# A change to a kernel

A Trainium2 kernel in raw Bass. Each change is traced through the code before it is run; then its result is given, and at the end why.

## The inputs

From the reference program:

~~~python
kernel_name = 'mk_macaron_d1_jaxref_r8_01b902'
~~~

The reference program's inputs, by name, type and shape:

~~~text
L0_attn_x: float32 [1, 1024, 256]
L0_attn_ln1_g: float32 [256]
L0_attn_ln1_b: float32 [256]
L0_attn_ln2_g: float32 [256]
L0_attn_ln2_b: float32 [256]
L0_attn_tm_g: float32 [256]
L0_attn_tm_b: float32 [256]
L0_attn_time_decay: float32 [256]
L0_attn_time_first: float32 [256]
L0_attn_Wk: float32 [256, 256]
L0_attn_Wv: float32 [256, 256]
L0_attn_Wr: float32 [256, 256]
L0_attn_Wo: float32 [256, 256]
L0_attn_bo: float32 [256]
L0_attn_cm_g: float32 [256]
L0_attn_cm_b: float32 [256]
L0_attn_Wck: float32 [256, 1024]
L0_attn_Wcv: float32 [1024, 256]
L0_attn_Wcr: float32 [256, 256]
L0_ffn_norm1_w: float32 [256]
L0_ffn_norm2_w: float32 [256]
L0_ffn_wq: float32 [256, 2048]
L0_ffn_wk: float32 [256, 512]
L0_ffn_wv: float32 [256, 512]
L0_ffn_wo: float32 [2048, 256]
L0_ffn_gate_w: float32 [256, 8]
L0_ffn_w1: float32 [8, 256, 512]
L0_ffn_w3: float32 [8, 256, 512]
L0_ffn_w2: float32 [8, 512, 256]
~~~

## The kernel

This version passes the check below. Parts that the changes do not touch are left out, as marked.

~~~python
from contextlib import ExitStack
import numpy as np
import concourse.bass as bass
from concourse import mybir
F32 = mybir.dt.float32
F32R = mybir.dt.float32r
BF16 = mybir.dt.bfloat16
F16 = mybir.dt.float16
I32 = mybir.dt.int32
U32 = mybir.dt.uint32
ALU = mybir.AluOpType
ACT = mybir.ActivationFunctionType
AX = mybir.AxisListType
P = 128
T, D = 1024, 256
NT, DC = T // P, D // P
HEADS, KVH, HD = 16, 4, 128
REP = HEADS // KVH
E, F = 8, 512
# ... lines 20 to 22 left out
RI = 1024
IC = RI // P
HALF = 512
# ... lines 26 to 46 left out
def group_order(more, opening=False, carry=False):
# ... lines 48 to 50 left out
    blocks = [("kk", 1, DUE["q1"] - DUE["q1_each"])] if opening else []
# ... lines 52 to 67 left out
    for i in range(NT + (EARLY if more else 0)):
# ... lines 69 to 76 left out
        if i >= NT:
            continue
# ... lines 79 to 96 left out
    for n, (w, k, at) in enumerate(blocks):
        before = [(what, *blocks[n - 1][:2]) for what in ("project", "crossed", "straight", "rotated")] if n else [None] * 4
        two = [(what, *blocks[n - 2][:2]) for what in ("rotated",)] if n > 1 else [None]
        free = {"kk": None, "q1": None, "q0": ("scores", 3, REP - 1), "k": ("scores", NT - 1, REP - 1)}[w]
        add("PE", ("project", w, k), 1.39, at, before[0], free, ("w_split", 0, 0) if w in ("q0", "k") else None)
        add("ACT", ("crossed", w, k), 1.22, at, ("project", w, k), before[1], two[0])
        add("DVE", ("straight", w, k), 0.6, at, ("crossed", w, k), before[2])
        add("Pool", ("rotated", w, k), 5.34, at, ("crossed", w, k), ("straight", w, k), before[3])
        if (w, k) == ("q1", REP - 1) and more:
            add("Pool", ("w_split", 0, 0), 5.4, at + 0.1, ("project", w, k), ("rotated", w, k))
# ... lines 107 to 121 left out
    for step, before in later:
        steps[step][3].append(before)
    leaves = {"scores": ["exp"], "project": ["straight"], "v": ["v_low"]}
    free_at = dict.fromkeys(("PE", "ACT", "DVE", "Pool"), 0.0)
    done, orders, slots = {}, {e: [] for e in free_at}, []
    while len(done) < len(steps):
        best = None
        for step, (engine, us, at, before) in steps.items():
            if step in done or any(x not in done for x in before):
                continue
            start = max([free_at[engine]] + [done[x] + (HOP if steps[x][0] != engine else 0.07 * (engine != "PE")) for x in before])
            if step[0] in leaves and len(slots) >= 2:
                user = slots[-2]
                left = [(what, *user[1:]) for what in leaves[user[0]]]
                if any(x not in done for x in left):
                    continue
# ... lines 138 to 141 left out
        _, start, step = best
        engine, us, _, _ = steps[step]
# ... lines 144 to 149 left out
def scores_at(i):
    w = (i + 1) * P
    if w <= HALF:
        return 0, [(0, w)]
    if w - HALF > P:
        return 0, [(0, HALF), (HALF, w)]
    return HALF - w // 2, [(0, w // 2), (w // 2, w)]
DUE = {"q1": 0.52, "q1_each": 0.55, "q0": 12.79, "q0_each": -0.87, "scores": -0.1, "max": 3.51, "exp": -10.28,
       "turn": 0.18, "high": -18.47, "low": 9.71, "values": 14.03, "attn_high": 10.81, "attn_low": 8.77, "out": 2.86,
       "added": -8.89, "project": 0.44, "crossed": 3.72, "straight": -8.98, "rotated": -8.26}
SLACK = {"PE": 0.08, "ACT": 0.49, "DVE": 0, "Pool": 0.19}
def slot_users(order):
    found, n, last = {}, 0, [None, None]
    for step in order["PE"]:
        if step[0] in ("scores", "project") or step == ("v", NT - 1, 0):
            found[step] = (n % 2, last[n % 2])
            last[n % 2] = step
            n += 1
# ... lines 168 to 175 stand in the diff
    for n in range(blocks):
        pe += [("late_turn", t, 0) for t in range(NT // 2, NT)] if n == 4 else []
        pe += [("project", *_first[n])]
        pe += [("v", n - 1, 0)] if n in (1, 2) else []
    pe += [("v", 2, 0)]
    for k in range(REP):
# ... lines 182 to 204 stand in the diff
C_TOKEN = C_SLOT + NS * E
C_CHOICE = C_TOKEN + NT
C_SPARE = C_CHOICE + TOPK * NT
C_PLACE = C_SPARE + NS
C_LEFT = C_PLACE + P
# ... lines 210 to 212 left out
def constants():
    inv = (1.0 / THETA ** (np.arange(0, HD, 2, dtype=np.float32) / np.float32(HD))).astype(np.float32)
    ang = np.arange(T, dtype=np.float32)[None, :] * inv[:, None]
    cos, sin = np.cos(ang).astype(np.float32), np.sin(ang).astype(np.float32)
    rope = np.concatenate([np.concatenate([cos, cos]), np.concatenate([-sin, sin])], axis=1)
# ... lines 218 to 220 left out
    before = (r[:, None] < r[None, :]).astype(np.float32) / P
# ... lines 222 to 233 left out
    return {
        "c_rope": np.ascontiguousarray(rope, np.float32),
# ... lines 236 to 238 left out
def macaron(nc, a, out, scratch):
    rows_dram, sum_dram = scratch
    sums = [sum_dram, out.rearrange("a t d -> (a t) d")]
    with ExitStack() as ctx:
        def sb(name, shape, dt=F32, c=ctx):
            return c.enter_context(nc.sbuf_tensor(name, shape, dt))
        def sem(name):
            return ctx.enter_context(nc.semaphore(name))
        ps = ctx.enter_context(nc.psum_tensor("ps", [P, 8, 512], F32))
        h = sb("h", [P, NT, D])
        rope = sb("rope", [P, 2, T])
# ... lines 250 to 296 left out
        half = sb("half", [P, 8])
        with ExitStack() as phase:
            tokT = sb("tokT", [P, 2, DC, T], F32R, c=phase)
            keysT = sb("keysT", [P, 2, T], F32R, c=phase)
            values = sb("values", [P, 2, NT, KVH * HD], F32R, c=phase)
            queriesT = sb("queriesT", [P, 2, REP, T], F32R, c=phase)
            straight = sb("straight", [P, 2, HALF], c=phase)
            crossed = sb("crossed", [P, 2, HALF], c=phase)
            probsT = sb("probsT", [P, 3, 2, REP * P], F32R, c=phase)
            attnT = sb("attnT", [P, 2, 2, REP * P], F32R, c=phase)
            w_in = sb("w_in", [P, DC, REP * HD + HD], c=phase)
            with ExitStack() as routing_phase:
                hT = sb("hT", [P, NT, DC, P], c=routing_phase)
            w_qkv = sb("w_qkv", [P, 2, DC, REP * HD + HD], F32R, c=phase)
            wo_in = sb("wo_in", [P, REP, D], c=phase)
            w_o = [None, None]
            with ExitStack() as opening_phase:
                w_v = sb("w_v", [P, 2, DC, KVH * HD], F32R, c=opening_phase)
            w_o[1] = sb("w_o_odd", [P, 2, REP, D], F32R, c=phase)
            w_o[0] = sb("w_o_even", [P, 2, REP, D], F32R, c=phase)
        wv_in = straight
# ... lines 318 to 387 left out
        S = {}
# ... lines 389 to 425 left out
        class Group:
# ... lines 427 to 439 left out
            def terms(self, block):
                n = self.qk[block]
                if self.first:
                    return straight4[:, n % 4, :], crossed4[n % 4]
                r = self.qk0 - len(_first) * (self.gg // KVH + 1) + n
                return straight[:, r % 2, :], crossed[:, r % 2, :]
            def qk_n(self, block):
                return self.qk0 + self.qk[block]
# ... lines 448 to 454 left out
        block = ctx.enter_context(nc.Block())
        @block.sync
        def _(sp):
# ... lines 458 to 469 left out
            def attention_weights(f):
                def load(g, first=False):
                    gg = f * KVH + g
                    sp.dma_start(w_in[:, :, 0:REP * HD], wq_d[:, :, bass.ds(g, 1), :]).then_inc(S["qkv_in"], 16)
                    sp.dma_start(w_in[:, :, REP * HD:], wk_d[:, :, bass.ds(g, 1), :]).then_inc(S["qkv_in"], 16)
                    if first:
# ... lines 476 to 480 left out
                        sp.dma_start(rope[:, :, 0:HALF], rope_dram[:, :, 0:HALF]).then_inc(S["rope_in"], 16)
                    if g == 0:
                        sp.dma_start(wv_in[:], wv_d).then_inc(S["wv_in"], 16)
                    if first:
                        sp.dma_start(rope[:, :, HALF:], rope_dram[:, :, HALF:]).then_inc(S["rope_late"], 16)
                        load_constants()
                    sp.dma_start(wo_in[:], wo_d[:, bass.ds(g, 1), :, :]).then_inc(S["wo_in"], 16)
                if f == 0:
# ... lines 489 to 491 left out
                    for dst in sums:
                        sp.dma_start(dst[T:T + P], given[0:P]).then_inc(S["spare_in"], 16)
# ... lines 494 to 500 left out
                for g in range(1, KVH):
                    sp.wait_ge(S["w_split"], 2 * (f * KVH + g))
                    sp.wait_ge(S["wo_split"], 2 * (f * KVH + g))
                    load(g)
            def mixing_weights():
# ... lines 506 to 518 left out
                for n in range(2):
                    half = slice(n * IC // 2, (n + 1) * IC // 2)
                    sp.wait_ge(S["ys_ready"], 2 * T // P + 3 + n)
                    sp.dma_start(Wcv[:, half], cv_dram[:, half]).then_inc(S["cv_in"], 16)
            def moe(f):
                sp.wait_ge(S["projected_qk"], 10 * KVH * (f + 1))
                load_expert(0)
                sp.wait_ge(S["scores_ready"], SOFT * KVH * (f + 1))
                for e in (1, 5, 6, 7):
                    load_expert(e)
                sp.wait_ge(S["pv_done"], NT * KVH * (f + 1))
# ... lines 530 to 535 left out
            def load_sums(f):
                sp.wait_ge(S["added"], 16 * SC * (f + 1))
                for n in range(NT // 2):
                    pair = slice(2 * n, 2 * n + 2)
# ... lines 540 to 546 left out
            for n in range(NT // 2):
                pair = slice(2 * n, 2 * n + 2)
# ... lines 549 to 555 left out
        @block.gpsimd
        def _(pool):
            def split(g_n, dst, src, arrived, need, signal):
                pool.wait_ge(S[arrived], need * (g_n + 1))
                one = ones[:, 0:1].rearrange("p (a b) -> p a b", a=1).broadcast_to([P, src.shape[1], src.shape[2]])
                pool.tensor_tensor(dst[:, 0], src, one, ALU.mult).then_inc(S[signal], 1)
                pool.wait_ge(S[signal], 2 * g_n + 1)
                pool.tensor_tensor(dst[:, 1], src, dst[:, 0].bitcast(F32), ALU.subtract).then_inc(S[signal], 1)
            def group(f, g, order):
                grp = Group(f, g, order)
                for what, i, k in order["Pool"]:
                    if what == "wo_split":
                        continue
                    if what == "w_split":
                        pool.wait_ge(S["projected_qk"], grp.qk_n(("q1", REP - 1)) + 1)
                        split(grp.gg + 1, w_qkv, w_in[:], "qkv_in", 32, "w_split")
# ... lines 572 to 589 stand in the diff
                    pool.wait_ge(S["rotated"], 3 * r + 1)
                    pool.wait_ge(S["straight_ready"], n + 1)
                    pool.tensor_tensor(dst[:, 0], direct, across, ALU.add).then_inc(S["rotated"], 1)
                    pool.wait_ge(S["rotated"], 3 * r + 2)
                    pool.tensor_tensor(direct, direct, across, ALU.add).then_inc(S["rotated"], 1)
                    pool.wait_ge(S["rotated"], 3 * r + 3)
                    pool.tensor_tensor(dst[:, 1], direct, dst[:, 0].bitcast(F32), ALU.subtract).then_inc(S["qk_ready"], 1)
                if order is SECOND or order is ORDERS[True]:
                    if g:
                        pool.wait_ge(S["out_ps"], 2 * NT * grp.gg)
                    else:
                        pool.wait_ge(S["v_done_ps"], NT * (f + 1))
                    split(grp.gg + 1, w_o[(grp.gg + 1) % 2], wo_in[:], "wo_in", 16, "wo_split")
            def add_halves(f):
# ... lines 604 to 610 left out
                for t in range(NT):
                    pool.wait_ge(S["out_added"], REP * (NT * KVH * f + NT * (KVH - 1) + t + 1))
                    if t == 4:
                        pool.wait_ge(S["halves_in"], 16 * (NT * f + 4))
                    pool.tensor_tensor(halves[:, t % 4, :], h[:, t, :], half[:, 0:1].broadcast_to([P, D]), ALU.mult
                                       ).then_inc(S["halved"], 1)
                    pool.wait_ge(S["halved"], NT * f + t + 1)
# ... lines 618 to 641 stand in the diff
                for g in range(1, KVH - 1):
                    group(f, g, ORDERS[True])
                group(f, KVH - 1, ORDERS[False])
                add_halves(f)
            def gather(f, tau):
# ... lines 647 to 659 left out
            def moe(f):
# ... lines 661 to 664 left out
                pool.wait_ge(S["row_ready"], f + 1)
                for tau in range(SC + 1):
                    if tau + 2 < NS:
                        gather(f, tau + 2)
                    if tau == 1:
# ... lines 670 to 683 stand in the diff
        def _(act):
            n_std = [0]
            def sqrt(k=1):
                n_std[0] += 1
                act.wait_ge(S["var_ready"], n_std[0])
                act.activation(std[:, 0:k, :], var[:, 0:k, :], ACT.Sqrt).then_inc(S["std_ready"], 1)
            def group(f, g, order):
                grp = Group(f, g, order)
                gg = grp.gg
                for what, i, k in order["ACT"]:
                    if what == "crossed":
                        n, (_, across), s = grp.qk_n((i, k)), grp.terms((i, k)), grp.slot(("project", i, k))
                        scale = SCALE if i in ("k", "kk") else 1.0
                        act.wait_ge(S["projected_qk"], n + 1)
                        if order is FIRST and grp.qk[i, k] >= 4:
                            act.wait_ge(S["qk_sum"], len(_first) * f + grp.qk[i, k] - 3)
                        elif order is FIRST and grp.qk[i, k] == 3 and f:
                            act.wait_ge(S["saved"], 16)
                        elif order is SECOND and grp.qk[i, k] == 0:
                            act.wait_ge(S["qk_ready"], n)
                        elif order is not FIRST:
                            act.wait_ge(S["qk_ready"], n - 1)
                        act.activation(across[0:64, :], ps[64:128, 2 * s, :], ACT.Copy, scale=scale)
                        act.activation(across[64:128, :], ps[0:64, 2 * s, :], ACT.Copy, scale=scale
                                       ).then_inc(S["cross_ready"], 1)
                    if what == "qk_high":
                        (direct, _), (_, _, dst) = grp.terms((i, k)), qk_place(i, k)
                        act.wait_ge(S["qk_sum"], len(_first) * f + grp.qk[i, k] + 1)
                        act.activation(dst[:, 0], direct, ACT.Copy).then_inc(S["qk_high"], 1)
# ... lines 713 to 715 left out
                    if what == "late_y":
                        take_y(f, i)
                    if what == "late_high":
                        token_high(f, 1, i)
                    if what == "v_high":
                        act.wait_ge(S["v_done_ps"], NT * f + i + 1)
                        act.activation(values[:, 0, i, :], ps[:, grp.v_bank(i), :], ACT.Copy).then_inc(S["v_high"], 1)
                    if what == "exp":
                        n, w, slot_n = softmax_n(gg, i, k), (i % NT + 1) * P, grp.slot(("scores", i, k))
                        m, r = (i % 2) * REP + k, (i % 4) * REP + k
                        at, _ = scores_at(i % NT)
                        if order is FIRST and f:
# ... lines 728 to 743 left out
            def first_weights(f):
                block = slice(0, REP * HD + HD * f)
                act.wait_ge(S["qkv_in"], 32 * (KVH * f + 1))
                act.activation(w_qkv[:, 0, :, block], w_in[:, :, block], ACT.Copy).then_inc(S["w_split"], 1)
            def first_key_weights():
                act.wait_ge(S["qkv_in"], 32)
                act.activation(w_qkv[:, 0, :, REP * HD:], w_in[:, :, REP * HD:], ACT.Copy).then_inc(S["first_key"], 1)
            def value_weights(f):
                act.wait_ge(S["wv_in"], 16 * (f + 1))
                act.activation(w_v[:, 0], wv_in[:], ACT.Copy).then_inc(S["wv_high"], 1)
            def stream_sqrt(half):
                n_std[0] += 1
                cols4 = slice(4 * half, 4 * half + 4)
# ... lines 757 to 762 left out
            def token_high(f, half, c):
                act.wait_ge(S["n1_in"], 16)
                act.wait_ge(S["turned"], NT * f + 4 * half + 4)
                act.activation(tokT[:, 0, c, half * HALF:(half + 1) * HALF], ps[:, 2 * c + half, :], ACT.Copy,
                               scale=cols[:, c, N1:N1 + 1]).then_inc(S["tokT_high"], 1)
            def stream_start(f):
                for t in range(0 if f else Y_DVE, NT // 2):
                    take_y(f, t)
                if f == 0:
                    first_weights(f)
                for c in range(DC):
                    token_high(f, 0, c)
                value_weights(f)
            def attention(f):
                group(f, 0, FIRST)
                group(f, 0, SECOND)
                for g in range(1, KVH - 1):
                    group(f, g, ORDERS[True])
                group(f, KVH - 1, ORDERS[False])
            def split_up(f, tau, k, e):
# ... lines 783 to 785 left out
                block = slice(k * DC * F, (k + 1) * DC * F)
                act.activation(parts13[:, par, 0, block], experts[:, bass.ds(e, 1), block], ACT.Copy
# ... lines 788 to 911 left out
            def high(half):
                for c in range(DC):
                    place = slice(1 + half * HALF, 1 + (half + 1) * HALF)
                    act.wait_ge(S["xT_done"], DC * half + c + 1)
                    act.activation(xT_high[:, c, place], xT[:, c, place], ACT.Copy).then_inc(S["xT_high"], 1)
            def squares(th):
                for ic in range(IC + 1):
                    n = th * IC + ic
                    if ic < IC:
                        act.wait_ge(S["ck_done"], n + 1)
                        if n >= 4:
                            act.wait_ge(S["kT_ready"], n - 3)
# ... lines 924 to 937 left out
            def rwkv():
                decays(6, NT)
                act.wait_ge(S["small_in"], 16 * 4)
                act.activation(cr_high[:], Wcr[:], ACT.Copy).then_inc(S["wk_high"], 1)
                for n in range(NT // 2):
                    act.wait_ge(S["x_sum"], n + 1)
                    act.activation(x[:, 2 * n:2 * n + 2, :].rearrange("p t d -> p (t d)"), ps[:, X_BANK[n], :], ACT.Copy
                                   ).then_inc(S["x_ready"], 1)
                act.wait_ge(S["xT_edge"], 1)
                act.activation(xT_high[:, :, 0:1], xT[:, :, 0:1], ACT.Copy).then_inc(S["xT_high"], 1)
                deviations(OUTER, 0, 2)
                outer(0)
                deviations(FIRST_NORM, 0)
                for n in range(2):
                    split_cv(n)
                deviations(OUTER, 1, 2)
                first_norm(0)
                take(0)
                deviations(FIRST_NORM, 1)
                mix_shifted(0)
                first_norm(1)
                take(1)
                mix_shifted(1)
                gates(0)
                gates(1)
                outer(1)
                gates(2)
                gates(3)
                deviations(INNER, 0)
                deviations(LAST_NORM, 0)
                last_norm(0)
                deviations(INNER, 1)
                high(0)
                squares(0)
                for n in range(4):
                    receptance(n)
                deviations(LAST_NORM, 1)
                last_norm(1)
                high(1)
                first_weights(1)
                squares(1)
                for n in range(4, NT):
                    receptance(n)
                stream_sqrt(0)
                stream_start(1)
# ... lines 983 to 987 left out
            rwkv()
            attention(1)
            moe(1)
        @block.vector
        def _(dve):
# ... lines 993 to 999 left out
            def stream_norms(half):
                n_std[0] += 1
                cols4 = slice(4 * half, 4 * half + 4)
                for t in range(4 * half, 4 * half + 4):
                    last = dve.bn_aggr(meanvar[:, t, :], stats[:, t, :])
                link(last)
                link(dve.tensor_scalar(var[:, 0, cols4], meanvar[:, cols4, 1], EPS, None, ALU.add))
                link(dve.reciprocal(std[:, 0, cols4], var[:, 0, cols4]))
                link(dve.tensor_tensor(var[:, 1, cols4], meanvar[:, cols4, 1], std[:, 0, cols4], ALU.mult))
                dve.tensor_scalar(var[:, 1, cols4], var[:, 1, cols4], EPS, None, ALU.add).then_inc(S["var_ready"], 1)
                return n_std[0]
            def scales(half, n):
                cols4 = slice(4 * half, 4 * half + 4)
                dve.wait_ge(S["std_ready"], n)
                link(dve.reciprocal(rstd[:, :, cols4], std[:, :, cols4]))
                link(dve.tensor_tensor(std[:, 0, cols4], rstd[:, 0, cols4], rstd[:, 1, cols4], ALU.mult))
                dve.scalar_tensor_tensor(out=std[:, 1, cols4], in0=meanvar[:, cols4, 0], scalar=-1.0, in1=std[:, 0, cols4],
                                         op0=ALU.mult, op1=ALU.mult).then_inc(S["scales_ready"], 1)
            def take_h(t):
                dve.tensor_scalar(h[:, t, :], x[:, t, :], meanvar[:, t, 0:1], rstd[:, 0, t:t + 1],
                                  ALU.subtract, ALU.mult).then_inc(S["h_ready"], 1)
            def token_low(f, half, c):
                place = slice(half * HALF, (half + 1) * HALF)
                dve.wait_ge(S["n1_in"], 16)
                dve.wait_ge(S["tokT_high"], 4 * f + 2 * half + c + 1)
# ... lines 1025 to 1030 stand in the diff
            link(dve.memset(ones16[:], 1.0 / P))
            def attention(f):
                if f == 0:
                    dve.wait_ge(S["x_in"], 16)
                    for t in range(NT // 2):
                        last = dve.bn_stats(stats[:, t, :], x[:, t, :])
                    link(last)
                    scales(0, stream_norms(0))
                    for t in range(Y_DVE):
                        dve.tensor_scalar(y[:, t, :], x[:, t, :], meanvar[:, t, 0:1], std[:, 0, t:t + 1],
                                          ALU.subtract, ALU.mult).then_inc(S["y_dve"], 1)
                    dve.wait_ge(S["first_key"], 1)
                    dve.tensor_tensor(w_qkv[:, 1, :, REP * HD:], w_in[:, :, REP * HD:], w_qkv[:, 0, :, REP * HD:].bitcast(F32),
                                      ALU.subtract).then_inc(S["first_key"], 1)
                    for t in range(NT // 2):
                        take_h(t)
                    for c in range(DC):
                        token_low(f, 0, c)
                    dve.wait_ge(S["x_in_last"], 16)
# ... lines 1050 to 1055 stand in the diff
                    link(dve.tensor_copy(causal[:, T - P:T], square[:, 1, :]))
                    dve.wait_ge(S["rope_in"], 16)
                group(f, 0, FIRST)
                if f == 0:
                    dve.wait_ge(S["rope_late"], 16)
                group(f, 0, SECOND)
# ... lines 1062 to 1068 left out
                for g in range(1, KVH - 1):
                    group(f, g, ORDERS[True])
                group(f, KVH - 1, ORDERS[False])
                dve.wait_ge(S["out_added"], REP * NT * KVH * (f + 1))
            def group(f, g, order):
                grp = Group(f, g, order)
                gg = grp.gg
                for what, i, k in order["DVE"]:
                    if what == "straight":
                        n, (direct, _), s = grp.qk_n((i, k)), grp.terms((i, k)), grp.slot(("project", i, k))
                        _, half, _ = qk_place(i, k)
                        dve.wait_ge(S["cross_ready"], n + 1)
                        if order is FIRST and grp.qk[i, k] >= 4:
                            dve.wait_ge(S["qk_ready"], n - 3)
                        dve.scalar_tensor_tensor(out=direct, in0=ps[:, 2 * s, :],
# ... lines 1084 to 1089 stand in the diff
                        dve.wait_ge(S["straight_ready"], n + 1)
                        dve.tensor_tensor(direct, direct, across, ALU.add).then_inc(S["qk_sum"], 1)
# ... lines 1092 to 1098 stand in the diff
                        scales(1, late[0])
                    if what == "late_h":
                        take_h(i)
                    if what == "late_low":
                        token_low(f, 1, i)
                    if what == "v_low":
                        dve.wait_ge(S["v_high"], NT * f + i + 1)
                        dve.tensor_tensor(values[:, 1, i, :], ps[:, grp.v_bank(i), :], values[:, 0, i, :].bitcast(F32), ALU.subtract
                                          ).then_inc(S["v_low"], 1)
                    if what == "max":
                        s, w, m = 2 * grp.slot(("scores", i, k)), (i % NT + 1) * P, (i % 2) * REP + k
                        dve.wait_ge(S["scores_ready"], softmax_n(gg, i, k) + 1)
                        at, _ = scores_at(i % NT)
# ... lines 1112 to 1115 left out
                    if what == "low":
                        m = turns_before(i) + k
                        dve.wait_ge(S["probsT_high"], TURNS * gg + m + 1)
                        dve.tensor_tensor(probsT[:, m % 3, 1, :], ps[:, 4 + m % 2, :], probsT[:, m % 3, 0, :].bitcast(F32),
                                          ALU.subtract).then_inc(S["probsT_low"], 1)
                    if what == "attn_low":
                        m = (i % 4) * REP
                        dve.wait_ge(S["attnT_high"], NT * gg + i + 1)
                        dve.tensor_tensor(attnT[:, i % 2, 1, :], ps[:, 6 + i % 2, :], attnT[:, i % 2, 0, :].bitcast(F32),
                                          ALU.subtract).then_inc(S["attnT_low"], 1)
                        dve.reciprocal(rowinv[:, m:m + REP], rowsum[:, m:m + REP]).then_inc(S["rowinv_ready"], 1)
                    if what == "added":
# ... lines 1128 to 1136 left out
                        if k == 1 and order is ORDERS[False] and i >= 0:
                            dve.wait_ge(S["out_added"], REP * (NT * gg + i + 1))
                            dve.scalar_tensor_tensor(out=w_in[:, 0, 0:D], in0=h[:, i, :], scalar=1.0 / D, in1=h[:, i, :],
                                                     op0=ALU.mult, op1=ALU.mult, accum_out=var[:, 1, i:i + 1]
                                                     ).then_inc(S["squared"], 1)
            def route(f):
# ... lines 1143 to 1160 left out
                link(dve.tensor_tensor(key[:], top[:, 1, :], top[:, 0, :], ALU.subtract))
# ... lines 1162 to 1180 left out
                link(dve.scalar_tensor_tensor(out=placef[:], in0=tilef[:], scalar=ROUND, in1=slotf[:],
                                              op0=ALU.subtract, op1=ALU.subtract))
# ... lines 1183 to 1218 left out
            def split_up(f, tau, k, e):
                par, block = tau % 2, slice(k * DC * F, (k + 1) * DC * F)
                dve.wait_ge(S["w13_high"], 2 * (NS * f + tau) + k + 1)
                dve.tensor_tensor(parts13[:, par, 1, block], experts[:, bass.ds(e, 1), block],
                                  parts13[:, par, 0, block].bitcast(F32), ALU.subtract).then_inc(S["w13_low"], 1)
            def take_xs(f, tau):
                par = tau % 2
                dve.wait_ge(S["xsT_high"], DC * (NS * f + tau + 1))
                for c in range(DC):
                    dve.scalar_tensor_tensor(
                        out=xsT[:, par, 1, c, :], in0=ps[:, 4 + par, c * P:(c + 1) * P], scalar=cols[:, c, N2:N2 + 1],
                        in1=xsT[:, par, 0, c, :].bitcast(F32), op0=ALU.mult, op1=ALU.subtract).then_inc(S["xsT_ready"], 1)
# ... lines 1231 to 1239 left out
            def ys_low(f, tau):
                dve.wait_ge(S["ys_ready"], NS * f + tau + 1)
                dve.scalar_tensor_tensor(
                    out=ys_parts[:, tau - SC, 1, :], in0=ps[:, 7, 0:D], scalar=slot_wts[:, tau:tau + 1],
                    in1=ys_parts[:, tau - SC, 0, :].bitcast(F32), op0=ALU.mult, op1=ALU.subtract).then_inc(S["ys_low"], 1)
# ... lines 1245 to 1360 left out
            def low(half):
# ... lines 1362 to 1366 left out
                for c in range(DC):
                    dve.wait_ge(S["xT_high"], 1 + DC * half + c + 1)
                    dve.tensor_tensor(xT_low[:, c, place], xT[:, c, place], xT_high[:, c, place].bitcast(F32), ALU.subtract
                                      ).then_inc(S["xT_low"], 1)
            def squares(th):
                for ic in range(IC + 1):
                    n = th * IC + ic
                    if ic < IC:
                        dve.wait_ge(S["ck_relu"], n + 1)
                        dve.tensor_tensor(relu[:, n % 4, :], relu[:, n % 4, :], relu[:, n % 4, :], ALU.mult).then_inc(S["ck_sq"], 1)
                    if ic:
                        n -= 1
                        dve.wait_ge(S["kT_high"], n + 1)
                        dve.tensor_tensor(kT_low[:, ic - 1, :], relu[:, n % 4, :], kT_high[:, ic - 1, :].bitcast(F32), ALU.subtract
                                          ).then_inc(S["kT_ready"], 1)
            def gated_value(n):
                dve.wait_ge(S["cr_sig"], n + 1)
                dve.wait_ge(S["cv_done"], n + 1)
                link(dve.tensor_tensor(rg[:, n % 4, 0:D], rg[:, n % 4, 0:D], ps[:, 4 + n % 4, 0:D], ALU.mult))
                dve.tensor_tensor(x[:, n, :], x[:, n, :], rg[:, n % 4, 0:D], ALU.add).then_inc(S["cv_used"], 1)
                dve.wait_ge(S["cv_used"], n + 1)
                return dve.bn_stats(stats[:, n, :], x[:, n, :])
            def rwkv():
# ... lines 1390 to 1475 left out
                gated_value(0)
                gated_value(1)
                low(1)
                gated_value(2)
                add_h(2)
# ... lines 1481 to 1493 stand in the diff
            attention(0)
            moe(0)
            rwkv()
            attention(1)
            moe(1)
        @block.tensor
        def _(pe):
            def spin(n, bank=4):
                for _ in range(n):
# ... lines 1503 to 1511 left out
            def attention(f):
# ... lines 1513 to 1520 left out
                group(f, 0, FIRST)
                group(f, 0, SECOND)
                for g in range(1, KVH - 1):
                    group(f, g, ORDERS[True])
                group(f, KVH - 1, ORDERS[False])
            def products(dst, lhsT, rhs, start, stop):
                pe.matmul(dst, lhsT[0], rhs[0], start=start, stop=False)
                pe.matmul(dst, lhsT[1], rhs[0], start=False, stop=False)
                return pe.matmul(dst, lhsT[0], rhs[1], start=False, stop=stop)
            def parts(tensor, *index):
                index += (slice(None),) * (len(tensor.shape) - 2 - len(index))
                return [tensor[(slice(None), part) + index] for part in range(2)]
            def group(f, g, order):
                grp = Group(f, g, order)
                gg = grp.gg
                every = slice(None)
                for step in order["PE"]:
                    what, i, k = step
                    if step in grp.users:
                        (s, user), of = grp.users[step], grp
                        if user is None and order is not FIRST:
                            of = Group(f, 0, FIRST) if g == 0 else Group(f, g - 1, SECOND if g == 1 else ORDERS[True])
# ... lines 1543 to 1547 left out
                        elif user is not None:
                            pe.wait_ge(S["straight_ready"], of.qk_n(user[1:]) + 1)
                    if what == "late_turn":
                        turn_tokens(f, i)
                    if what == "v":
                        if i == 0:
                            pe.wait_ge(S["wv_low"], f + 1)
# ... lines 1555 to 1560 left out
                        for c in range(DC):
                            last = products(ps[:, grp.v_bank(i), :], parts(tokT, c, slice(i * P, (i + 1) * P)), parts(w_v, c),
                                            c == 0, c == DC - 1)
                        last.then_inc(S["v_done_ps"], 1)
                    if what == "project":
                        if order is FIRST and i == "k" and f == 0:
                            pe.wait_ge(S["first_key"], 2)
                        else:
                            pe.wait_ge(S["w_split"], 2 * (gg + (1 if i in ("q1", "kk") or order is FIRST else 2)))
                        col, half, _ = qk_place(i, k)
                        for c in range(DC):
                            last = products(ps[:, 2 * s, :], parts(w_qkv, c, slice(col, col + HD)),
                                            parts(tokT, c, slice(half * HALF, (half + 1) * HALF)), c == 0, c == DC - 1)
                        last.then_inc(S["projected_qk"], 1)
                    if what == "scores":
                        if order is FIRST and i == 0:
                            pe.wait_ge(S["qk_ready"], 10 * gg + k + 2)
                        elif i % NT == 0 and k == 0 and order is not FIRST:
                            pe.wait_ge(S["qk_ready"], 10 * (gg + i // NT) + 5)
                        if i == 4:
                            pe.wait_ge(S["qk_ready"], 10 * gg + 6 + k + 1)
# ... lines 1582 to 1585 left out
                        q = parts(queriesT, k, slice(i * P, (i + 1) * P))
                        at, cuts = scores_at(i)
                        pair = ps[:, 2 * s:2 * s + 2, :].rearrange("p b n -> p (b n)")
                        for n, (lo, hi) in enumerate(cuts):
                            last = products(pair[:, at + lo:at + hi], q, parts(keysT, slice(lo, hi)), True, True)
# ... lines 1591 to 1653 left out
            def up(f, tau):
                par = tau % 2
                for k in range(2):
                    pe.wait_ge(S["w13_low"], 2 * (NS * f + tau) + k + 1)
                    for c in range(DC):
                        if k == 0:
                            pe.wait_ge(S["xsT_ready"], DC * (NS * f + tau) + c + 1)
                        block = slice((k * DC + c) * F, (k * DC + c + 1) * F)
# ... lines 1662 to 1775 left out
            def squares_in(th):
# ... lines 1777 to 1789 left out
                for t in range(4):
                    n = th * 4 + t
                    pe.wait_ge(S["ck_relu"], th * IC + 4 + t + 1)
# ... lines 1793 to 1797 left out
            def value(n):
                pe.wait_ge(S["kT_ready"], IC * (n // 4 + 1))
# ... lines 1800 to 1806 left out
            def rwkv():
                pe.wait_ge(S["dec_done"], NT)
                for t in range(NT):
                    last = pe.matmul(ps[:, 7, 0:D], ones[:], decT[:, t, :], start=(t == 0), stop=(t == NT - 1))
                last.then_inc(S["decsum_ps"], 1)
                spin(SPINS[3], 6)
                turn_half(0)
                decayed(0)
                decayed(1).then_inc(S["m_done"], 1)
                turn_half(1)
                gates(0)
                pe.wait_ge(S["z_sum"], 1)
                for k in range(DC):
                    for n, summand in enumerate((Wvg, bdW)):
                        for c in range(DC):
                            last = pe.matmul(ps[:, 2, k:k + 1], summand[:, c, k * P:(k + 1) * P], ones[:, 0:1],
                                             start=(n + c == 0), stop=(n + c == DC))
                last.then_inc(S["vs_ps"], 1)
                pe.wait_ge(S["vmix_ready"], 1)
                for c in range(DC):
                    last = pe.matmul(ps[:, 3, 0:D], vmix[:, c:c + 1].broadcast_to([P, P]), Wo[:, c, :], start=(c == 0), stop=(c == DC - 1))
                last.then_inc(S["u_done"], 1)
                for n in range(1, NT // 2):
                    gates(n)
                spin(SPINS[4], 0)
                pe.wait_ge(S["r_ready"], 2)
                last_half(0)
                pe.wait_ge(S["wk_low"], 5)
                spin(SPINS[5], 0)
                squares_in(0)
                value(0)
                value(1)
                value(2)
                pe.wait_ge(S["cr_sig"], 4)
                last_half(1)
                value(3)
                squares_in(1)
                value(4)
                value(5)
                pe.wait_ge(S["cr_sig"], NT)
                for t in range(NT // 2):
                    turn_tokens(1, t)
                value(6)
                value(7)
# ... lines 1851 to 1877 left out
~~~

## The check

Each version is built for the chip and then run in the instruction-level simulator with its race detector on. The run must end, and the outputs must be finite and agree with the reference within bounds. A version can fail by a data race, a semaphore race, a deadlock, NaN or inf, wrong values, a read of memory that it has not written, or a refusal by the build. The simulator fills memory that was never written with NaN and refuses most reads of bytes that still belong to an earlier tile. The race detector takes semaphore waits and drains, with what follows from them, as order. Queue order serves between TensorE's matmuls and transposes, except in the row-tile case below; on another engine it does not order a compute instruction's write after an earlier compute instruction's read, whatever the distance. It also counts as data races, when nothing orders them, two engines on one PSUM bank and 32-partition quadrant, reads included; two matmuls from different row tiles of one tiling mode into one bank and quadrant; and two Pool instructions in which different Q7 cores both read or both write the same 16 partitions, the cores being counted from each operand's start partition. A wait on an engine's compute instruction covers its earlier compute instructions. Most reads of SBUF or PSUM bytes last written under another tensor's name are refused, padding included.

## Change 1, to the kernel above

~~~diff
--- before.py
+++ after.py
@@ -168,8 +168,6 @@
     return found, last
 _first = [("k", 0)] + [("q0", k) for k in range(REP)]
 V_BANK = [4, 5, 7, 6, 1, 3, 7]
-def on_pool(n):
-    return n % 3 == 0
 def opening():
     pe, act, dve, pool = [], [], [], []
     blocks, early = len(_first), len(_first) + REP
@@ -182,23 +180,22 @@
         pe += [("scores", i, k) for i in range(EARLY)]
         pe += [("v", 3 + k, 0)] if k < REP - 1 else []
     for n in range(early):
-        act += [("late_high", c, 0) for c in range(DC)] if n == 4 else []
         act += [("crossed", *_first[n])] if n < blocks else []
         act += [("late_sqrt", 0, 0)] if n == 0 else []
-        act += [("late_y", t, 0) for t in range(NT // 2, NT)] if n == 1 else []
         act += [("qk_high", *_first[n - 2])] if 0 <= n - 2 < blocks else []
+        act += [("late_y", t, 0) for t in (2 * n, 2 * n + 1)] if n in (2, 3) else []
+        act += [("late_high", c, 0) for c in range(DC)] if n == 4 else []
         act += [("exp", i, n - 4) for i in range(EARLY) if 0 <= n - 4 < REP]
         act += [("v_high", n - 5, 0)] if 0 <= n - 5 < 4 else []
-        dve += [("straight", *_first[n])] if n < blocks else []
+        dve += [("straight", *_first[n]), ("times_sines", *_first[n])] if n < blocks else []
         dve += [("late_scales", 0, 0)] if n == 0 else []
-        dve += [("qk_sum", *_first[n - 1])] if 0 <= n - 1 < blocks else []
-        dve += [("qk_low", *_first[n - 2])] if 0 <= n - 2 < blocks and not on_pool(n - 2) else []
+        dve += [("qk_sum", *_first[n])] if n < blocks else []
+        dve += [("qk_low", *_first[n - 1])] if 0 <= n - 1 < blocks else []
         dve += [("late_low", c, 0) for c in range(DC)] if n == 4 else []
-        dve += [("late_h", t, 0) for t in (2 * n - 2, 2 * n - 1)] if n in (3, 4) else []
+        dve += [("late_h", NT // 2, 0)] if n == 4 else []
         dve += [("max", i, n - 4) for i in range(EARLY) if 0 <= n - 4 < REP]
         dve += [("v_low", n - 5, 0)] if 0 <= n - 5 < 4 else []
-        pool += [("times_sines", *_first[n])] if n < blocks else []
-        pool += [("qk_low", *_first[n - 2])] if 0 <= n - 2 < blocks and on_pool(n - 2) else []
+        dve += [("late_h", t, 0) for t in range(NT // 2 + 1, NT)] if n == early - 2 else []
     return {"PE": pe, "ACT": act, "DVE": dve, "Pool": pool}
 FIRST = opening()
 C_KEY, C_THR, C_BEFORE, C_SLOT = 0, 8, 72, 136
@@ -572,18 +569,7 @@
                         continue
                     _, half, dst = qk_place(i, k)
                     n, (direct, across) = grp.qk_n((i, k)), grp.terms((i, k))
-                    if what == "qk_low":
-                        pool.wait_ge(S["qk_high"], len(_first) * f + grp.qk[i, k] + 1)
-                        if grp.qk[i, k] or f:
-                            pool.wait_ge(S["qk_ready"], n)
-                        pool.tensor_tensor(dst[:, 1], direct, dst[:, 0].bitcast(F32), ALU.subtract
-                                           ).then_inc(S["qk_ready"], 1)
-                        continue
                     pool.wait_ge(S["cross_ready"], n + 1)
-                    if what == "times_sines":
-                        pool.tensor_tensor(across, across, rope[:, 1, half * HALF:(half + 1) * HALF], ALU.mult
-                                           ).then_inc(S["sines_in"], 1)
-                        continue
                     r = n - len(_first) * (f + 1)
                     pool.tensor_tensor(across, across, rope[:, 1, half * HALF:(half + 1) * HALF], ALU.mult
                                        ).then_inc(S["rotated"], 1)
@@ -618,24 +604,19 @@
                     pool.indirect_dma_start(
                         out=sums[f], out_offset=bass.IndirectOffsetOnAxis(ap=token_ids[:, t:t + 1], axis=0),
                         in_=halves[:, t % 4, :], in_offset=None, compute_op=ALU.add).then_inc(S["halves_in"], 16)
-            def first_weights(f):
-                pool.wait_ge(S["w_split"], 2 * KVH * f + 1)
-                block = slice(0, REP * HD + HD * f)
+            def first_weights():
+                pool.wait_ge(S["w_split"], 1)
+                block = slice(0, REP * HD)
                 pool.tensor_tensor(w_qkv[:, 1, :, block], w_in[:, :, block], w_qkv[:, 0, :, block].bitcast(F32), ALU.subtract
                                    ).then_inc(S["w_split"], 1)
-            def value_weights(f):
-                pool.wait_ge(S["wv_high"], f + 1)
-                pool.tensor_tensor(w_v[:, 1], wv_in[:], w_v[:, 0].bitcast(F32), ALU.subtract).then_inc(S["wv_low"], 1)
             def attention(f):
                 if f == 0:
                     pool.wait_ge(S["h_ready"], NT // 2)
-                    first_weights(f)
-                    value_weights(f)
+                    first_weights()
                     pool.wait_ge(S["rope_in"], 16)
-                group(f, 0, FIRST)
-                if f == 0:
                     pool.wait_ge(S["rope_late"], 16)
                 pool.wait_ge(S["qk_ready"], 10 * KVH * f + len(_first))
+                pool.wait_ge(S["h_ready"], NT * (f + 1))
                 pool.wait_ge(S["consts_ready"], 1)
                 split(f * KVH, w_o[0], wo_in[:], "wo_in", 16, "wo_split")
                 group(f, 0, SECOND)
@@ -670,14 +651,8 @@
                         pool.wait_ge(S["halves_in"], 16 * NT * (f + 1))
                     if tau:
                         scatter(f, tau - 1)
-            def rwkv():
-                pool.wait_ge(S["kT_ready"], 2 * IC)
-                pool.wait_ge(S["h_ready"], NT + NT // 2)
-                first_weights(1)
-                value_weights(1)
             attention(0)
             moe(0)
-            rwkv()
             attention(1)
             moe(1)
         @block.scalar
@@ -1025,6 +1000,9 @@
                 dve.scalar_tensor_tensor(
                     out=tokT[:, 1, c, place], in0=ps[:, 2 * c + half, :], scalar=cols[:, c, N1:N1 + 1],
                     in1=tokT[:, 0, c, place].bitcast(F32), op0=ALU.mult, op1=ALU.subtract).then_inc(S["xT_ready"], 2)
+            def value_weights(f):
+                dve.wait_ge(S["wv_high"], f + 1)
+                dve.tensor_tensor(w_v[:, 1], wv_in[:], w_v[:, 0].bitcast(F32), ALU.subtract).then_inc(S["wv_low"], 1)
             dve.memset(ones[:], 1.0)
             dve.memset(causal[:, 0:T - P], 0.0)
             dve.memset(half[:], 0.5)
@@ -1050,6 +1028,7 @@
                     for t in range(NT // 2, NT):
                         last = dve.bn_stats(stats[:, t, :], x[:, t, :])
                     link(last)
+                    value_weights(f)
                     late[0] = stream_norms(1)
                     dve.wait_ge(S["square_in"], 16)
                     dve.tensor_copy(square16[:], square[:]).then_inc(S["consts_ready"], 1)
@@ -1084,6 +1063,9 @@
                                                  scalar=SCALE if i in ("k", "kk") else 1.0,
                                                  in1=rope[:, 0, half * HALF:(half + 1) * HALF],
                                                  op0=ALU.mult, op1=ALU.mult).then_inc(S["straight_ready"], 1)
+                    if what == "times_sines":
+                        n, (_, across) = grp.qk_n((i, k)), grp.terms((i, k))
+                        dve.tensor_tensor(across, across, rope[:, 1, 0:HALF], ALU.mult).then_inc(S["sines_in"], 1)
                     if what == "qk_sum":
                         n, (direct, across) = grp.qk_n((i, k)), grp.terms((i, k))
                         dve.wait_ge(S["sines_in"], len(_first) * f + grp.qk[i, k] + 1)
@@ -1092,7 +1074,6 @@
                     if what == "qk_low":
                         n, (direct, _), (_, _, dst) = grp.qk_n((i, k)), grp.terms((i, k)), qk_place(i, k)
                         dve.wait_ge(S["qk_high"], len(_first) * f + grp.qk[i, k] + 1)
-                        dve.wait_ge(S["qk_ready"], n)
                         dve.tensor_tensor(dst[:, 1], direct, dst[:, 0].bitcast(F32), ALU.subtract
                                           ).then_inc(S["qk_ready"], 1)
                     if what == "late_scales":
@@ -1481,13 +1462,17 @@
                 add_h(3)
                 link(gated_value(3))
                 squares(1)
-                scales(0, stream_norms(0))
+                first_half = stream_norms(0)
+                dve.wait_ge(S["w_split"], 2 * KVH + 1)
+                dve.tensor_tensor(w_qkv[:, 1], w_in[:], w_qkv[:, 0].bitcast(F32), ALU.subtract).then_inc(S["w_split"], 1)
+                scales(0, first_half)
+                gated_value(4)
                 for t in range(NT // 2):
                     take_h(t)
-                gated_value(4)
                 gated_value(5)
                 for c in range(DC):
                     token_low(1, 0, c)
+                value_weights(1)
                 gated_value(6)
                 link(gated_value(7))
                 late[0] = stream_norms(1)
~~~

### Trace

1. The hunks, in order.
- `on_pool` is deleted.
- `opening()`: ACT `late_y` moves from n = 1 to n = 2 and 3, and `late_high` moves after `qk_high`. DVE gains `times_sines`, its `qk_sum` goes from n-1 to n, its `qk_low` from n-2 to n-1 and for every block, and `late_h` moves to n = 4 and `early - 2`. The Pool list becomes empty.
- Pool `group`: the `qk_low` and `times_sines` branches go (`qk_ready`, `sines_in`, `qk_high`).
- Pool `attention`: the FIRST group and `value_weights` go, `first_weights` is for f = 0 only, and a wait on `h_ready` is added.
- Pool `rwkv` goes.
- DVE gains `value_weights` (`w_v[:, 1]`, `wv_in`, `wv_low`), with a call for f = 0.
- DVE gains a `times_sines` branch and loses `qk_low`'s wait on `qk_ready`.
- DVE `rwkv` gains the `w_qkv[:, 1]` split (`w_split`), `value_weights(1)` and a new place for `gated_value(4)`.

2. `late_h` and the new Pool wait. `_first` has 1 + REP = 5 blocks, and `early` = 9, so `early - 2` = 7. Tile 4 is taken at n = 4 and tiles 5 to 7 at n = 7. With the four earlier `take_h` calls, `h_ready` gets 8 for f = 0 and 16 for f = 1. Pool's `NT * (f + 1)` asks for 8 and 16. The counts match, provided that DVE reaches n = 7.

3. `times_sines` on DVE. It reads `across`, which ACT writes before `cross_ready`. The preceding `straight` on DVE waits `cross_ready` at n + 1. `qk_sum` then waits `sines_in` and `straight_ready`, so the in-place product is complete before it is added. ACT reuses `crossed4[0]` for block 4 only after `qk_sum` reaches 1. Both SBUF inputs are fp32 and legal on VectorE. Data order holds here.

4. `value_weights` on DVE, f = 0. It waits `wv_high` 1. ACT gives that after `token_high`, which needs `turned`, which needs only the first-half tokens. Those are normalised before DVE reaches this call. PE's `v` waits `wv_low` f + 1, one increment per f, as before. `wv_in` is `straight`, which the SECOND group overwrites on DVE. The `link` calls of `stream_norms(1)` that follow appear to wait on later DVE work, which would cover this read; `link` itself is left out.

5. `w_split` for f = 1. ACT and Pool give 2 for weight 0, then Pool's three splits give 6, making 8. ACT's `first_weights(1)` makes 9, DVE waits `2 * KVH + 1` = 9 and makes 10. SP's reload for g = 1 asks for 2 * 5 = 10, which covers DVE's read of `w_in`. Does `w_qkv[:, 1]` overlap an RWKV buffer still in use at the earlier moment? That layout is left out, so this is not decided here.

6. The new DVE order against ACT's order, first trips.
- ACT n = 0: crossed 0, `late_sqrt`. n = 1: crossed 1. n = 2: crossed 2, `qk_high` 0, `late_y` 4 and 5. n = 3: crossed 3, `qk_high` 1, `late_y` 6 and 7.
- DVE n = 0: straight 0, sines 0, `late_scales`, `qk_sum` 0. n = 1: straight 1, sines 1, `qk_sum` 1, `qk_low` 0.
- `qk_low` 0 waits `qk_high` 1. ACT reaches it after crossed 2, for which PE's project 2 needs straight 0. That has been issued.
- At DVE n = 2, `qk_low` 1 needs ACT's n = 3, which is after crossed 3 and `late_y` 4 and 5. Project 3 needs straight 1, and `late_y` follows `late_scales`, which DVE issued at n = 0 after ACT's `late_sqrt`. It proceeds.

7. DVE n = 3: `qk_low` 2 waits `qk_high` 3, which is ACT's n = 4 after crossed 4. PE's project 4 stands behind `late_turn` 4 to 7, whose tokens come from `late_y` at ACT n = 2 and 3. It needs straight 2, issued at DVE n = 2. Crossed 4 waits `qk_sum` 1, long met. `qk_high` for block 2 waits `qk_sum` 3, met at DVE n = 2. This trip also proceeds.

8. DVE n = 4. The list is straight 4, sines 4, `qk_sum` 4, `qk_low` 3, then `late_low`, `late_h` 4 and only then `max` (i, 0). The line for `qk_low` is `dve.wait_ge(S["qk_high"], len(_first) * f + grp.qk[i, k] + 1)`, so block 3 asks for 4 when f = 0. Straight 4 itself waits `qk_ready` 1, met by `qk_low` 0.

9. Where is the fourth `qk_high`? `act += [("qk_high", *_first[n - 2])]` puts block 3 at ACT's n = 5. ACT's n = 4 list is crossed 4, `qk_high` 2, `late_high` 0 and 1, then `[("exp", i, n - 4) for i in range(EARLY) ...]`, that is `exp` (i, 0). So `exp` (0, 0) stands in front of `qk_high` 3.

10. Does `exp` (0, 0) need `max` (0, 0)? Both branches index `m` as `(i % 2) * REP + k`, the per-row statistic of this query head. The exact wait is among the lines left out, but the softmax shift is the output of `max`. DVE issues `max` (0, 0) only after `qk_low` 3. The cycle is therefore: `qk_low` 3 waits `qk_high` 4; ACT reaches that only after `exp` (0, 0); `exp` waits for `max` (0, 0); DVE reaches that only after `qk_low` 3. ScalarE and VectorE queues are strict FIFO by the Trainium skill's PSUM page, so neither can step past its wait.

11. Can anything break the cycle? `qk_high` is incremented only in the ACT branch shown. `EARLY` is left out, but `if order is FIRST and i == 0` under `scores` shows that the opening group does contain scores, so it is at least 1. In the earlier order, DVE at n = 4 ran `qk_low` for block n - 2 = 2 at most, whose `qk_high` precedes `exp` on ACT; moving to n - 1 crosses that point. For blocks 0 to 2 no `exp` lies between, which is why the first three trips pass.

12. Remaining places. Pool waits for `qk_ready` 5, but only `qk_low` 0 to 2 arrive, so Pool stops too. PE's scores for heads k = 0 and 1 need `qk_ready` 2 and 3 and can issue, but that does not release DVE. The f = 1 code is not reached.

13. Weighing. The semaphore totals, weight splits and sine product hold on the printed lines. A possible overlap of `w_qkv[:, 1]` stays undecided and lies later. The DVE/ACT cycle in the first opening group is met on every schedule, with no data fault seen before it. The forecast is a hang in `attention(0)`, with DVE at `qk_low` of block 3 and ACT at `exp` (0, 0).

Verdict before the run: it deadlocks (chance of passing: 5 in 100).

### Result

The version deadlocked.

~~~text
DeadlockException: Deadlock detected!
simulate(): machine quiescent with 18 timeline(s) still parked — deadlock:
  Core 0: DVE waits for ACT, ACT waits for DVE.
  Core 0: DVE is stuck at I-5062 (TensorTensor, kernel.py:1077): qk_high (Sem150) is 3 and must be >= 4. ACT I-1494 (Activation, kernel.py:687) would add 1, but comes 2 instructions after I-1490, where ACT i
~~~

## Trying a fix

Steps 8 to 11 found this fault. DVE is stuck in `qk_low`, where `qk_high` is 3 and must be >= 4, so the block is 3. The missing increment comes 2 instructions after I-1490 on ACT; the message is cut there. `qk_low` needs ACT's own n - 2 stagger.

~~~diff
--- before.py
+++ after.py
@@ -191,5 +191,5 @@
         dve += [("late_scales", 0, 0)] if n == 0 else []
         dve += [("qk_sum", *_first[n])] if n < blocks else []
-        dve += [("qk_low", *_first[n - 1])] if 0 <= n - 1 < blocks else []
+        dve += [("qk_low", *_first[n - 2])] if 0 <= n - 2 < blocks else []
         dve += [("late_low", c, 0) for c in range(DC)] if n == 4 else []
         dve += [("late_h", NT // 2, 0)] if n == 4 else []
~~~

DVE now runs `qk_low` 2 before `max` (i, 0), and blocks 3 and 4 at n = 5 and 6, where ACT's matching `qk_high` needs only maxima already issued. Scores for heads 0 to 3 need `qk_ready` 2 to 5, each reached before its `max`. Straight 4 still finds `qk_ready` 1. All five blocks stay on DVE. The remaining risk is the second-layer `w_qkv[:, 1]` split and the moved `value_weights`, whose buffer overlaps are not printed. Chance of passing: 76 in 100.

The patched version passed the check.

The run confirms that the lag of two ends the hang and that the later split and `value_weights` pass in simulation; it was not run on a chip. The patch cures the fault and adds no wait. It gives up the change's earlier place for `qk_low`, but all five blocks stay on DVE. Putting `qk_low` of the trip behind the `max` line is another place to mend, not tried. That `exp` needs only issued maxima rests on its left-out wait.

## Why change 1 failed

The deciding rule is in-order issue: by the Trainium skill's PSUM page, ScalarE and VectorE queues are strict FIFO. Before the change, DVE's `qk_low` lagged by two, as `qk_high` does on ACT, and `on_pool(3)` put block 3 on Pool, so no DVE `max` stood behind it. The patched version keeps block 3 on DVE and passes, so the lag of two is enough. A chip would hang too (not run).

The trace in hindsight. The forecast was right, and steps 9 and 10 decided it. Step 12 checked only `qk_ready` for the scores of head 1. `slot_users` deals out two slots in turn, so if `EARLY` (left out) is 2 or more, those scores reuse a slot whose last user is a score of head 0, and the `exp` that frees it never runs. That they can issue is therefore unsupported, though nothing in the forecast hangs on it. Step 10 rested on the left-out wait of `exp`; "ACT waits for DVE" in the message supports it. Step 4 leaned on the left-out `link`. Step 5 left open whether `w_qkv[:, 1]` overlaps an RWKV buffer; the patched version keeps that split unchanged and passes, so the check finds no fault there.

To carry over. When a change moves a consumer earlier in one engine's hand-written order, find its producer in the other engine's order. Check whether a wait that needs, directly or through another engine, something the first engine issues after the consumer now stands before that producer.
